# A change to a kernel

A Trainium2 kernel in raw Bass. Each change is traced through the code before it is run; then its result is given, and at the end why.

## The inputs

From the reference program:

~~~python
kernel_name = 'mk_gnn_preln_d2_gnn_r8_2a121a'
~~~

The reference program's inputs, by name, type and shape:

~~~text
x: float32 [1250, 512]
src: int32 [40000]
dst: int32 [40000]
edge_attr_64: float32 [40000, 64]
edge_weight: float32 [40000]
L0_gnn_W1: float32 [1088, 512]
L0_gnn_b1: float32 [512]
L0_gnn_W2: float32 [512, 512]
L0_gnn_b2: float32 [512]
L0_gnn_W3: float32 [1024, 512]
L0_gnn_b3: float32 [512]
L0_gnn_W4: float32 [512, 512]
L0_gnn_b4: float32 [512]
L0_gnn_gamma: float32 [512]
L0_gnn_beta: float32 [512]
L1_gnn_U: float32 [512, 64]
L1_gnn_s: float32 [64]
L1_gnn_Vt: float32 [64, 512]
L1_gnn_bias: float32 [512]
~~~

## The kernel

This version passes the check below. Parts that the changes do not touch are left out, as marked.

~~~python
import concourse.bass as bass
from concourse import mybir
from concourse.alu_op_type import AluOpType as ALU
from contextlib import ExitStack
F32 = mybir.dt.float32
F32R = mybir.dt.float32r
I32 = mybir.dt.int32
ACT = mybir.ActivationFunctionType
AX = mybir.AxisListType
P = 128
H = 512
KC = H // P
N = 1250
NCH = -(-N // P)
NP = NCH * P
NTAIL = N - (NCH - 1) * P
E = 40000
SUB = 4
G = SUB * P
NG = -(-E // G)
FULL = E // G
ETAIL = E - FULL * G
ED = 64
R = 64
WIN = 32
LN_EPS = 1e-5
XMAX = 20.0
SQ = 2.0 ** 32
LNSQ = 32 * 0.6931471805599453
HALF = [(0, 64), (64, 128)]
ZERO_DMAS = 5
M_EARLY = 6
TA = 4
TB = 3
BATCH = [(0, 2), (2, 5), (5, NCH)]
NBLK = [(0, 512), (512, 512), (1024, 256)]
NPAIR = N // 2 + 1
Q = 4
QC = NP // Q
HALFN = NP // 2
EQ = 8
EC = NP // EQ
EWIN = 16
KEYS = EQ * EWIN
HSUB = SUB // 2
SBLK = [(0, HALFN // 2), (HALFN // 2, NPAIR - HALFN // 2)]
BLK = [range(0, 4), range(4, 8), range(8, NCH)]
# ... lines 48 to 54 stand in the diff
    def __add__(self, n):
        return At(self.reg, self.const + n)
    def val(self, mult=1, add=0):
        c = self.const * mult + add
        return c if self.reg is None else self.reg * (2 * SUB * mult) + c
    def group(self, mult=1, add=0):
        c = self.const // SUB * mult + add
        return c if self.reg is None else self.reg * (2 * mult) + c
    def pair(self, mult, add=0):
        c = self.const // (2 * SUB) * mult + add
        return c if self.reg is None else self.reg * mult + c
    @property
    def j(self):
        return self.const % SUB
    @property
    def par(self):
        return self.const // SUB % 2
    def has(self, n):
        return self.reg is not None or 0 <= self.const < n
def slots(eng, first, head, tail, last, step):
    for s in range(first, head):
        step(At(None, s))
    with eng.Fori(head // (2 * SUB), tail // (2 * SUB)) as i:
        for k in range(2 * SUB):
            step(At(i, k))
    for s in range(tail, last):
        step(At(None, s))
class Work:
    def __init__(self):
        self.of = {}
    def on(self, engine):
        def keep(program):
            self.of[engine] = program
        return keep
def stages(nc, wide_i, known, prologue, edge_narrow, edge_general, node, conv_general, final):
    def run(engine, e):
        prologue.of[engine](e)
        known(e)
        span = e.value_load(wide_i[0:1, 0:1], min_val=0, max_val=NP)
        with e.If(span < WIN):
            edge_narrow.of[engine](e)
        with e.Else():
            edge_general.of[engine](e)
        node.of[engine](e)
        with e.If(span > WIN - 1):
            conv_general.of[engine](e)
        final.of[engine](e)
    with nc.Block() as blk:
        @blk.vector
        def _(e):
            run("vector", e)
        @blk.gpsimd
        def _(e):
            run("gpsimd", e)
        @blk.scalar
        def _(e):
            run("scalar", e)
        @blk.sync
        def _(e):
            run("sync", e)
        @blk.tensor
        def _(e):
            run("tensor", e)
class Chain:
    def __init__(self, s, s_gather, s_go):
        self.s, self.s_gather, self.s_go = s, s_gather, s_go
        self.n = self.g = 0
    def run(self, engine, e, steps, t=0):
        total_n = sum(by for who, by, _ in steps if who != "gather")
        total_g = sum(by for who, by, _ in steps if who == "gather")
        n, g, after_gather = self.n, self.g, False
        for who, by, step in steps:
# ... lines 127 to 150 left out
def gnn_two_layers(nc, x, src_idx, dst_rows, src_cols, dst_cols, eaT, ew_cols, W1, b1, W2, b2, W3, b3, W4, b4,
# ... lines 152 to 179 left out
    with ctx:
        pst, sb, _ = scope()
# ... lines 182 to 237 left out
            e.wait_ge(q_w3, 16)
            e.tensor_copy(W3h[:], W3raw[:]).then_inc(s_w3x, 1)
            e.wait_ge(s_w3x, 1)
            e.tensor_tensor(W3l[:], W3raw[:], W3h[:], ALU.subtract).then_inc(s_w3x, 1)
        def xpart(e, b, f):
            n0, w = BLK[b][0] * P, len(BLK[b]) * P
            if b == 0 and f == 0:
                e.wait_ge(s_w3x, 2)
            if b:
                e.wait_ge(s_t, KC * (b - 1) + f + 1)
            for c in range(KC):
                for wt, a in ((W3h, nTh), (W3h, nTl), (W3l, nTh)):
                    e.matmul(pu[f][:, 0:w], wt[:, c, f * P:(f + 1) * P], a[:, c, n0:n0 + w],
                             start=c == 0 and wt is W3h and a is nTh, stop=False, skip_group_check=True)
        est, sb, _ = scope()
        base_b = sb("base_b", [P, NG, 4])
        base_i = sb("base_i", [1, 3 * NG], I32)
        W2h = sb("W2h", [P, KC, H], F32R)
        W2raw, W2l = twice(sb, "W2l", [P, KC, H])
        b2b = sb("b2b", [P, H])
        iota_q = sb("iota_q", [P, EC])
        iota_k = sb("iota_k", [P, KEYS])
        scol8 = sb("scol8", [P, NG * SUB])
        kcol = sb("kcol", [P, NG * SUB])
        wcol_hl = sb("wcol_hl", [P, NG * SUB, 2], F32R)
        xg = [sb("xg0", [P, SUB, H], F32R), xg1]
        zero = sb("zero", [P, H])
        ident_r = sb("ident_r", [P, P], F32R)
        idx = [sb(f"idx{i}", [P, SUB], I32) for i in range(2)]
        ea = [sb(f"ea{i}", [P, G]) for i in range(2)]
        db = [sb(f"db{i}", [64, G], I32) for i in range(2)]
        q_z = sem("q_z")
        q_in = [sem(f"e_in{i}") for i in range(2)]
        q_ix = [sem(f"e_ix{i}") for i in range(2)]
        q_ga = [sem(f"e_ga{i}") for i in range(2)]
        eaW2 = sb("eaW2", [P, H], F32R)
        eaW1 = [sb(f"eaW1_{i}", [P, H], F32R) for i in range(2)]
        def zero_agg(e, i):
            e.dma_start(agg_d[i * NP // ZERO_DMAS:(i + 1) * NP // ZERO_DMAS, :].rearrange("(p c) n -> p c n", p=P),
                        zero[:].rearrange("p (c n) -> p c n", c=1).to_broadcast([P, 2, H])).then_inc(q_z, 16)
        def zero_m(e, i, landed):
            e.dma_start(M_d[i * P * EQ:(i + 1) * P * EQ, :].rearrange("(p r b) n -> p r (b n)", p=P, b=2),
                        zero[:, 0:2 * EC].rearrange("p (r n) -> p r n", r=1).to_broadcast([P, EQ // 2, 2 * EC]))\
             .then_inc(landed, 16)
        def newton(e, link, var, r, t):
            link(e.tensor_tensor(t, r, r, ALU.mult))
            link(e.tensor_tensor(t, t, var, ALU.mult))
            link(e.tensor_scalar(t, t, -0.5, 1.5, ALU.mult, ALU.add))
            link(e.tensor_tensor(r, r, t, ALU.mult))
        st, sb1, ps1 = scope()
        with st:
            xs = sb1("xs", [P, NCH, H])
            hs = xs
            w1raw, w1l = twice(sb1, "w1l", [P, 2 * KC, H])
            wcraw = sb1("wcraw", [P, H])
            b1b = sb1("b1b", [P, H])
            dsti = sb1("dsti", [NG, G], I32)
            dcoli = sb1("dcoli", [P, NG * SUB], I32)
            scoli = sb1("scoli", [P, NG * SUB], I32)
            scolf = sb1("scolf", [P, NG * SUB])
            rem = sb1("rem", [P, NG * SUB])
            wcol = sb1("wcol", [P, NG * SUB])
            win = sb1("win", [NG, 4])
            mx = sb1("mx", [NG, 2])
            span = sb1("span", [NG, 3])
            far = sb1("far", [1, 5])
            iota_i = sb1("iota_i", [P, WIN], I32)
            iota_qi = sb1("iota_qi", [P, EC], I32)
            iop_i = sb1("iop_i", [P, 1], I32)
            stats = sb1("stats", [P, NCH, 6])
            mv = sb1("mv", [P, NCH, 2])
            var = sb1("var", [P, NCH])
            lnv = sb1("lnv", [P, NCH])
            tmp = sb1("tmp", [P, NCH])
            tb = [sb1(f"tb{i}", [P, H]) for i in range(TB)]
            sb1("room", [P, 160])
            tbh = [sb1(f"tbh{i}", [P, H], F32R) for i in range(TB)]
            tbl = [sb1(f"tbl{i}", [P, H], F32R) for i in range(TB)]
            ps1("spare")
            pT = [ps1(f"pT{i}") for i in range(2)]
            pA = [ps1(f"pA{i}") for i in range(2)]
            pB = [ps1(f"pB{i}") for i in range(TB)]
            q_x = [sem(f"q_x{i}") for i in range(len(BATCH))]
            q_dst = sem("q_dst")
            q_col = sem("q_col")
            q_w1 = [sem(f"q_w1_{i}") for i in range(2)]
            q_w2 = sem("q_w2")
            q_b1 = sem("q_b1")
            q_b2 = sem("q_b2")
            q_win = sem("q_win")
            q_winb = sem("q_winb")
            q_sa = [sem(f"q_sa{i}") for i in range(TA)]
            q_sb = [sem(f"q_sb{i}") for i in range(TB)]
            c_g = Line(sem("c_g"))
            c_v = Line(sem("c_v"))
            c_a = sem("c_a")
            c_hT = sem("c_hT")
            c_tr = sem("c_tr")
            c_hi = sem("c_hi")
            c_lo = sem("c_lo")
            c_A = sem("c_A")
            c_B = sem("c_B")
            c_ta = sem("c_ta")
            c_tb = sem("c_tb")
            c_pad = sem("c_pad")
            v = {}
            prologue = Work()
            def a_stored(e):
                for i in range(TA):
                    e.wait_ge(q_sa[i], 16 * len(range(i, NCH, TA)))
            def b_stored(e, n=NCH):
                for i in range(TB):
                    e.wait_ge(q_sb[i], 32 * len(range(i, n, TB)))
            def store_b(e, c):
                i = c % TB
                if c == 0:
                    e.wait_ge(q_b1, 16)
                e.wait_ge(c_B, c + 1)
                if c >= TB:
                    e.wait_ge(q_sb[i], 32 * (c // TB))
                e.tensor_tensor(tb[i][:], pB[i][:, :], b1b[:], ALU.add).then_inc(c_tb, 1)
                e.wait_ge(c_tb, 3 * c + 1)
                e.tensor_copy(tbh[i][:], tb[i][:]).then_inc(c_tb, 1)
                e.wait_ge(c_tb, 3 * c + 2)
                e.tensor_tensor(tbl[i][:], tb[i][:], tbh[i][:], ALU.subtract).then_inc(c_tb, 1)
            def evac(e, c):
                i = c % 2
                e.wait_ge(c_tr, c + 1)
                e.activation(nTh[:, :, c * P:(c + 1) * P], pT[i][:, :].rearrange("p (k n) -> p k n", k=KC),
                             ACT.Copy).then_inc(c_hi, 1)
                if c >= 1:
                    store_a(e, c - 1)
            def store_a(e, c):
                i = c % TA
                e.wait_ge(c_A, c + 1)
                if c >= TA:
                    e.wait_ge(q_sa[i], 16 * (c // TA))
                e.activation(ta[i][:], pA[c % 2][:, :], ACT.Copy).then_inc(c_ta, 1)
            @prologue.on("vector")
            def _(e):
                def link(ins):
                    c_v.inc(ins)
                    e.wait_ge(c_v.sem, c_v.n)
                def later():
                    e.wait_ge(c_v.sem, c_v.n)
                def variances(i):
                    c0, c1 = BATCH[i]
                    e.wait_ge(q_x[i], (16, 16, 32)[i])
                    for c in range(c0, c1):
                        c_v.inc(e.bn_stats(stats[:, c, :], xs[:, c, :]))
# ... lines 388 to 441 left out
                def bases():
# ... lines 443 to 452 left out
                    link(e.tensor_scalar(far[0:1, 3:4], far[0:1, 3:4], float(BROWS * P - WIN), float(NP), ALU.is_gt, ALU.mult))
# ... lines 454 to 535 left out
            def _(e):
                e.wait_ge(c_g.sem, 4)
                def table(c, half, bank):
                    n = 0
                    for a, w, part in ((nTh, w1h, "w1h"), (nTl, w1h, None), (nTh, w1l, "w1l")):
                        if part and c == 0:
                            e.wait_ge(c_v.sem, v[part, half])
                        if half == 0 and a is nTl:
# ... lines 544 to 614 left out
                    rows = slice(c * P, (c + 1) * P)
                    e.wait_ge(c_tb, 3 * c + 3)
                    e.dma_start(Bh_d[rows, :], tbh[c % TB][:].bitcast(F32)).then_inc(q_sb[c % TB], 16)
                    e.dma_start(Bl_d[rows, :], tbl[c % TB][:].bitcast(F32)).then_inc(q_sb[c % TB], 16)
            def settled(e):
                e.wait_ge(c_B, NCH)
                e.wait_ge(c_ta, NCH)
                e.wait_ge(c_tb, 3 * NCH)
                a_stored(e)
                b_stored(e)
                e.wait_ge(q_z, 16 * (ZERO_DMAS + M_EARLY))
                e.wait_ge(q_b2, 16)
                for i in range(2):
                    e.wait_ge(q_in[i], 48)
                    e.wait_ge(q_ga[i], 64)
        e_narrow, e_general, node, c_general, final = (Work() for _ in range(5))
        with est:
            edge_narrow(e_narrow, scope, sem, locals())
            edge_general(e_general, scope, sem, locals())
        xst, sb, _ = scope()
        with xst:
            x1 = sb("x1", [P, NCH, H])
            S = sb("S", [P, NCH, R])
            sel = sb("sel", [P, H], F32R)
            s_sum = sem("k_sum")
            q_v = sem("k_v")
            s_bhl = sem("s_bhl")
            node_stage(node, scope, sem, locals())
            conv_general(c_general, scope, sem, locals())
            final_stage(final, sem, locals())
        stages(nc, wide_i, lambda e: e.wait_ge(c_v.sem, v["wide"]), prologue, e_narrow, e_general, node, c_general, final)
def edge_narrow(work, scope, sem, k):
    ident, iota_w, iota_p, base_b, base_i, drel = (k[n] for n in ("ident", "iota_w", "iota_p", "base_b", "base_i", "drel"))
    W2h, W2l, b2b, eaW2, eaW1 = (k[n] for n in ("W2h", "W2l", "b2b", "eaW2", "eaW1"))
    iota_q, iota_k, scol8, kcol, wcol_hl, q_z, M_d = (
        k[n] for n in ("iota_q", "iota_k", "scol8", "kcol", "wcol_hl", "q_z", "M_d"))
    ident_r, ev, mev, load_w3, load_ag, split_w3x, xpart, s_fin, s_agg = (
        k[n] for n in ("ident_r", "ev", "mev", "load_w3", "load_ag", "split_w3x", "xpart", "s_fin", "s_agg"))
    load_v3, zero_m = k["load_v3"], k["zero_m"]
    xg, idx, ea, db, q_in, q_ix, q_ga = (k[n] for n in ("xg", "idx", "ea", "db", "q_in", "q_ix", "q_ga"))
    b_stored, store_b, q_b2, c_ta, c_tb = (k[n] for n in ("b_stored", "store_b", "q_b2", "c_ta", "c_tb"))
    A_d, Bh_d, Bl_d, agg_d, eaT, src_idx, dst_rows = (k[n] for n in ("A_d", "Bh_d", "Bl_d", "agg_d", "eaT", "src_idx", "dst_rows"))
    PRE_AHEAD = 5
    ACT_MSG = 1
    DVE_PRE = 4
    DVE_MSG = 2
    SEG_LAG = 3
    PREP_AHEAD = (9, 8, 6)
    GATHER_AHEAD = {2: (10, (0,)), 3: (9, (1,)), 0: (8, (2,)), 1: (7, (3,))}
    EV_LAG = 7
    ACC_LAG = 8
    ONE_LAG = 2
    ACCS = 2
    MBUF = 2 * SUB
    ADJ_AHEAD = 1
    ADJ_EV_LAG = 4
    ADJ_LAG = {2: (6, 0), 0: (8, 1)}
    BACK = 2
    FIRST, LOOP0 = -10, 16
    LOOP1 = 4 * FULL - 16
    LAST = 4 * NG + EV_LAG + 2
    PRES = 4 * NG
    MSGS = 4 * FULL + 1
    assert (LOOP1 - LOOP0) % 8 == 0 and G * FULL + ETAIL == E and 0 < ETAIL <= P
    st, sb, ps = scope()
    with st:
        M1 = [sb(f"M1_{i}", [P, G], F32R) for i in range(2)]
        M2 = [sb(f"M2_{i}", [P, G], F32R) for i in range(2)]
        hTh = [sb(f"hTh{i}", [P, KC, G], F32R) for i in range(2)]
        hTl = [sb(f"hTl{i}", [P, KC, G], F32R) for i in range(2)]
        rp = [sb(f"rp{i}", [P, G]) for i in range(2)]
# ... lines 686 to 691 stand in the diff
        bp = [ps(f"bp{i}") for i in range(2)]
        pm = ps("pm")
        bm = [ps(f"bm{i}") for i in range(4)]
        bs = ps("bs")
        start_bank = bp + [pm, bs]
        start_r = rp + rm
        start_t = tp + tm[0:2]
        q_win = [sem(f"e_win{i}") for i in range(2)]
        q_acc = sem("e_acc")
        s_go = sem("e_go")
        s_prep = sem("e_prep")
        s_oh = sem("e_oh")
        s_pre = sem("e_pre")
        s_msg = sem("e_msg")
        s_seg = sem("e_seg")
        a_pre = sem("a_pre")
        v_sq = sem("v_sq")
        a_msg = sem("a_msg")
        v_pre = sem("v_pre")
        g_pre = sem("g_pre")
        s_ealow = sem("e_ealow")
        v_msg = sem("v_msg")
        v_bias = sem("v_bias")
        a_ev = sem("a_ev")
        v_adj = sem("v_adj")
        s_adj = sem("e_adj")
        a_adj = sem("a_adj")
        q_adj = sem("e_adjq")
        q_zlate = sem("e_zlate")
        s_ev = sem("e_ev")
        ORDER = [(0, 0), (1, 0), (0, 2), (2, 0), (0, 3), (1, 2), (3, 0), (1, 3), (2, 2), (2, 3), (3, 2), (3, 3)]
        def first(u):
            return u.reg is None and u.const < SUB
        def second(u):
            return u.reg is None and SUB <= u.const < SUB + 2
        def pick(u, start, steady):
            return start[u.const] if first(u) else steady[u.const % 2]
        def free(u):
            return u.val(2, 1 - 2 * SUB) if second(u) else u.val(2, 1 - 2 * BACK)
        def exps(u, k):
            if first(u):
                return ORDER.index((u.const, k)) + 1
            return u.val(3, {0: 1, 2: 2, 3: 3}[k])
        def tail(u):
            return u.reg is None and u.const >= 4 * FULL
        def wait(e, s, val):
            if not (isinstance(val, int) and val < 1):
                e.wait_ge(s, val)
        def rows(e, p, b):
            e.dma_start(eaW1[p][0:32, :].bitcast(F32), Bh_d[bass.ds(b, WIN), :]).then_inc(q_win[p], 16)
            e.dma_start(eaW1[p][32:64, :].bitcast(F32), Bl_d[bass.ds(b, WIN), :]).then_inc(q_win[p], 16)
        def copy(e, p, n):
            e.dma_start(M1[p][64:128, 0:n].bitcast(F32), M2[p][64:128, 0:n].bitcast(F32)).then_inc(q_win[p], 16)
        @work.on("sync")
        def _(e):
            def inputs(u):
                p, n = u.par, ETAIL if tail(u) else G
                wait(e, q_ga[p], u.pair(64, 0))
                e.dma_start(idx[p][:], src_idx[bass.ds(u.group(), 1), :, :].rearrange("a p s -> (a p) s"))\
                 .then_inc(q_ix[p], 16)
                wait(e, s_ealow, u.group(1, -1))
                for a, b in HALF:
                    e.dma_start(ea[p][a:b, 0:n], eaT[:, bass.ds(u.group(G), n)]).then_inc(q_in[p], 16)
                e.dma_start(db[p][:, 0:n], dst_rows[bass.ds(u.group(), 1), 0:n].to_broadcast([64, n]))\
                 .then_inc(q_in[p], 16)
            def window(u):
                p, n = u.par, ETAIL if tail(u) else G
                b = e.value_load(base_i[0:1, bass.ds(u.group(3), 1)], min_val=0, max_val=NP - WIN)
                wait(e, s_pre, u.val(1, -4))
                rows(e, p, b)
                e.wait_ge(s_prep, u.group(2, 1))
                copy(e, p, n)
            def loads(u):
                inputs(u)
                window(u)
            e.wait_ge(s_pre, 1)
            inputs(At(None, 8))
            for i in range(M_EARLY, NCH):
                zero_m(e, i, q_zlate)
            b_stored(e)
            window(At(None, 8))
            loads(At(None, 12))
            with e.Fori(2, FULL // 2) as i:
                loads(At(i, 0))
                loads(At(i, 4))
            load_w3(e)
            loads(At(None, 4 * FULL))
            e.wait_ge(s_pre, 4 * FULL)
            load_v3(e)
            e.wait_ge(q_acc, 16 * ACCS * EARLY[0])
            load_ag(e, 0)
            e.wait_ge(q_acc, 16 * ACCS * EARLY[1])
        @work.on("gpsimd")
        def _(e):
            def gather(u, ts):
                p, r = u.par, ETAIL if tail(u) else P
                if 0 in ts:
                    e.wait_ge(q_ix[p], u.pair(16, 16))
                    wait(e, s_pre, u.val(1, -4))
                e.sem_inc(s_go, 1)
                for t in ts:
                    e.indirect_dma_start(out=xg[p][0:r, t, :].bitcast(F32), out_offset=None, in_=A_d,
                                         in_offset=bass.IndirectOffsetOnAxis(ap=idx[p][0:r, t:t + 1], axis=0))\
# ... lines 795 to 801 stand in the diff
                e.tensor_tensor(hTl[p][:, j, 0:w], pick(u, start_t, tp)[:, 0:w], hTh[p][:, j, 0:w], ALU.subtract)\
                 .then_inc(g_pre, 1)
            def base(u):
                return e.value_load(base_i[0:1, bass.ds(u.group(3), 1)], min_val=0, max_val=NP - WIN)
            def accumulate(u, a, b):
                if a == 0:
                    e.wait_ge(s_ev, u.group(1, 1))
                wait(e, q_acc, u.group(16 * ACCS, 16 * a))
                if a:
                    e.sem_inc(s_go, 1)
                e.dma_start(agg_d[bass.ds(b, WIN), :], ev[u.par][a * WIN:(a + 1) * WIN, :], accum_op=ALU.add)\
                 .then_inc(q_acc, 16)
            def adjacency(u, half):
                b = e.value_load(base_i[0:1, bass.ds(u.group(3, 1 + half), 1)], min_val=0, max_val=NP - EWIN)
                if half == 0:
                    e.wait_ge(a_adj, u.group(1, 1))
                wait(e, q_adj, u.group(32, 16 * half))
                if half:
                    e.sem_inc(s_go, 1)
                e.dma_start(M_d[bass.ds(b * EQ, KEYS), :], mev[u.par][:, half * EC:(half + 1) * EC], accum_op=ALU.add)\
                 .then_inc(q_adj, 16)
            def step(s):
                if (s + DVE_PRE).has(PRES):
                    low(s + DVE_PRE)
                if s.j in GATHER_AHEAD:
                    ahead, ts = GATHER_AHEAD[s.j]
                    u = s + ahead
                    if u.reg is None and u.const == 4 * FULL:
                        ts = tuple(t for t in ts if t == 0)
                    if s.reg is None and s.const in (-2, -1):
                        ts = (0, 1) if s.const == -1 else ()
                    if ts and u.has(MSGS) and not (u.reg is None and u.const < 2 * SUB):
                        gather(u, ts)
                q = s + -ACC_LAG
                if q.j == 1 and q.has(4 * FULL):
                    if q.reg is None and q.const == 1:
                        e.wait_ge(q_z, 16 * (ZERO_DMAS + M_EARLY))
                    held[0] = base(q)
                    accumulate(q, 0, held[0])
                if s.j in ADJ_LAG:
                    lag, half = ADJ_LAG[s.j]
                    if (s + -lag).has(4 * FULL):
                        if half == 0 and s.reg is None and s.const == lag:
                            e.wait_ge(q_z, 16 * (ZERO_DMAS + M_EARLY))
                            e.wait_ge(q_zlate, 16 * (NCH - M_EARLY))
                        adjacency(s + -lag, half)
                if q.j == 3 and q.has(4 * FULL):
                    accumulate(q, 1, held[0])
            held = [None]
            slots(e, FIRST, LOOP0, LOOP1, LAST, step)
            held[0] = base(At(None, 4 * FULL))
            accumulate(At(None, 4 * FULL), 0, held[0])
            adjacency(At(None, 4 * FULL), 0)
            e.wait_ge(q_acc, 16 * (ACCS * FULL + 1))
            e.wait_ge(q_adj, 16 * (2 * FULL + 1))
            e.sem_inc(s_agg, 1)
        @work.on("tensor")
        def _(e):
            def gathered(u):
                j, p, w, bank = u.j, u.par, ETAIL if tail(u) else G, pick(u, start_bank, bp)
                if not first(u):
                    e.wait_ge(v_pre, free(u))
                if j == 0:
                    e.wait_ge(q_ga[p], u.pair(64, 16 if tail(u) else 64))
                for t in range(SUB if w == G else 1):
                    r = min(P, w)
                    e.matmul(bank[:, t * P:t * P + r].bitcast(F32R), xg[p][0:r, t, j * P:(j + 1) * P], ident_r[0:r, 0:r],
                             start=t == 0, stop=False, is_transpose=True, skip_group_check=True)
            def products(u):
                j, p, w, bank = u.j, u.par, ETAIL if tail(u) else G, pick(u, start_bank, bp)
                if j == 0:
                    e.wait_ge(q_win[p], u.pair(48, 48))
# ... lines 874 to 878 left out
            def msg(u):
# ... lines 880 to 882 left out
                for c in range(KC):
                    if j == 0:
                        e.wait_ge(g_pre, u.val(1, c + 1))
                    for a, w in ((hTh, W2h), (hTl, W2h), (hTh, W2l)):
                        last = e.matmul(bank[0:r, :], a[p][:, c, j * P:j * P + r], w[:, c, :], start=False,
                                        stop=c == KC - 1 and w is W2l, skip_group_check=True)
                last.then_inc(s_msg, 1)
            def adjacency(u):
                i, r, half = u.const % 2, ETAIL if tail(u) else P, pm[:, u.j // HSUB * EC:(u.j // HSUB + 1) * EC]
                if u.j == 0:
                    wait(e, a_adj, u.group())
                e.wait_ge(v_adj, u.val(2, 2))
                e.matmul(half, khl[i][0:r, 0, :], so[i][0:r, :], start=u.j % HSUB == 0, stop=False, skip_group_check=True)
                e.matmul(half, khl[i][0:r, 1, :], so[i][0:r, :], start=False, stop=u.j % HSUB == HSUB - 1 or tail(u),
                         skip_group_check=True).then_inc(s_adj, 1)
            def seg(u):
                p, last, r = u.par, tail(u), ETAIL if tail(u) else P
                n = 1 if last else SUB
                first = u + (1 - n)
# ... lines 902 to 904 left out
                for j in range(n):
                    m = e.matmul(bs[j * WIN:(j + 1) * WIN, :], oh[p][0:r, j, :], tm[(first.const + j) % MBUF][0:r, :],
                                 start=True, stop=True)
                m.then_inc(s_seg, 1)
            def step(s):
                if (s + PRE_AHEAD).has(PRES):
                    gathered(s + PRE_AHEAD)
                    products(s + PRE_AHEAD)
                if s.has(MSGS):
                    msg(s)
                    adjacency(s)
                q = s + -SEG_LAG
                if (q.j == SUB - 1 and q.has(4 * FULL)) or (q.reg is None and q.const == 4 * FULL):
                    seg(q)
                if s.reg is None and s.const in (MSGS, MSGS + 1):
                    xpart(e, 0, s.const - MSGS)
            e.wait_ge(c_tb, 3 * (NCH - 2) + 1)
            for j in range(SUB):
                gathered(At(None, j))
            for j in range(SUB):
                products(At(None, j))
# ... lines 926 to 928 left out
            e.wait_ge(v_msg, MSGS)
            e.wait_ge(a_adj, NG)
        @work.on("scalar")
        def _(e):
            def pre_chain(u, k):
                w = ETAIL if tail(u) else G
                t = pick(u, start_r, rp)[:, 0:w]
                if k == 0:
                    if not first(u):
# ... lines 938 to 946 left out
            def msg_chain(m, k):
                r = ETAIL if tail(m) else P
                t = rm[m.const % 2][0:r, :]
# ... lines 950 to 961 left out
            def adjacency(u):
                e.wait_ge(s_adj, u.val(1, 1 if tail(u) else SUB))
                wait(e, q_adj, u.group(32, -32))
                n = EC if tail(u) else 2 * EC
                e.activation(mev[u.par][:, 0:n], pm[:, 0:n], ACT.Copy).then_inc(a_adj, 1)
# ... lines 967 to 970 left out
            def step(s):
                u, m, q, g = s + PRE_AHEAD, s + -ACT_MSG, s + -EV_LAG, s + -ADJ_EV_LAG
                for pre, k in ((1, 0), (0, 0), (0, 1), (1, 2), (0, 2), (1, 3), (0, 3)):
                    if pre and u.has(PRES):
                        pre_chain(u, k)
                    if not pre and m.has(MSGS):
                        msg_chain(m, k)
                    if not pre and k == 0 and g.j == 0 and g.has(MSGS):
                        adjacency(g)
                    if not pre and k == 0 and q.j == 0 and q.has(4 * FULL):
# ... lines 981 to 986 left out
            b_stored(e, BROWS)
            rows(e, 0, b[0])
            rows(e, 1, b[1])
            for j, k in ORDER:
                pre_chain(At(None, j), k)
            slots(e, SUB - PRE_AHEAD, LOOP0, LOOP1, LAST, step)
        @work.on("vector")
        def _(e):
            def prep(u, k):
                p, n, gs = u.par, ETAIL if tail(u) else G, bass.ds(u.group(), 1)
                if k == 0:
                    e.wait_ge(q_in[p], u.pair(48, 48))
                    wait(e, s_pre, u.val(1, -4))
                    e.tensor_copy(M2[p][:, 0:n], ea[p][:, 0:n]).then_inc(s_prep, 1)
                elif k == 2:
                    e.wait_ge(s_prep, u.group(2, 1))
                    e.tensor_tensor(M2[p][0:64, 0:n], ea[p][0:64, 0:n], M2[p][0:64, 0:n], ALU.subtract)\
                     .then_inc(s_ealow, 1)
                else:
                    e.tensor_scalar(M1[p][0:64, 0:n], db[p][:, 0:n], base_b[0:64, gs, 0], iota_p[0:64, :],
                                    ALU.subtract, ALU.is_equal).then_inc(s_prep, 1)
            def onehot(u):
                n = 1 if tail(u) else SUB
                wait(e, s_seg, u.group(1, -1))
                e.tensor_tensor(oh[u.par][:, 0:n, :],
                                iota_w[:].rearrange("p (s w) -> p s w", s=1).to_broadcast([P, n, WIN]),
                                drel[:, bass.ds(u.val(), n)].rearrange("p (s w) -> p s w", w=1).to_broadcast([P, n, WIN]),
                                ALU.is_equal).then_inc(s_oh, 1)
            def square(u):
                w = ETAIL if tail(u) else G
                t = pick(u, start_r, rp)[:, 0:w]
                e.wait_ge(a_pre, exps(u, 0))
                e.scalar_tensor_tensor(t, t, 2.0 * SQ, t, ALU.add, ALU.mult).then_inc(v_sq, 1)
            def pre(u, k):
                w, p, j = ETAIL if tail(u) else G, u.par, u.j
                t = pick(u, start_t, tp)[:, 0:w]
                if k == 0:
                    e.wait_ge(a_pre, exps(u, 3))
                    if not first(u):
                        e.wait_ge(g_pre, u.val(1, 1 - SUB if second(u) else -1))
                    e.scalar_tensor_tensor(t, pick(u, start_r, rp)[:, 0:w], 1.0, pick(u, start_bank, bp)[:, 0:w],
                                           ALU.subtract, ALU.mult).then_inc(v_pre, 1)
                    return
                e.wait_ge(v_pre, u.val(2, 1))
                if j == 0:
                    wait(e, s_msg, u.val(1, -4))
                e.tensor_copy(hTh[p][:, j, 0:w], t).then_inc(v_pre, 1)
            def msg(m):
                r = ETAIL if tail(m) else P
                wait(e, s_seg, m.group(1, -1))
                e.wait_ge(a_msg, m.val(4, 4))
                e.scalar_tensor_tensor(tm[m.const % MBUF][0:r, :], rm[m.const % 2][0:r, :], 1.0, bm[m.j][0:r, :],
                                       ALU.subtract, ALU.mult).then_inc(v_msg, 1)
            def bias(m):
                e.wait_ge(v_msg, m.val(1, 1))
                e.tensor_copy(bm[m.j][:, :], b2b[:]).then_inc(v_bias, 1)
            def adjacency(u):
                i, r, c = u.const % 2, ETAIL if tail(u) else P, bass.ds(u.val(), 1)
                wait(e, s_adj, u.val(1, -1))
                e.tensor_scalar(so[i][0:r, :], iota_q[0:r, :], scol8[0:r, c], None, ALU.is_equal).then_inc(v_adj, 1)
                e.scalar_tensor_tensor(khl[i][0:r, :, :],
                                       iota_k[0:r, :].rearrange("p (a k) -> p a k", a=1).to_broadcast([r, 2, KEYS]),
                                       kcol[0:r, c],
                                       wcol_hl[0:r, c, :].rearrange("p a (h k) -> p (a h) k", k=1).bitcast(F32)
                                       .to_broadcast([r, 2, KEYS]), ALU.is_equal, ALU.mult).then_inc(v_adj, 1)
            def evac(u):
                n = ACCS * WIN
                if tail(u):
                    e.wait_ge(s_seg, u.group(1, 1))
                    wait(e, q_acc, u.group(16 * ACCS, -16 * ACCS))
                    e.tensor_copy(ev[u.par][0:WIN, :], bs[0:WIN, :]).then_inc(s_ev, 1)
                    return
                e.wait_ge(a_ev, u.group(1, 1))
                e.tensor_tensor(ev[u.par][:], bs[n:2 * n, :], ev[u.par][:], ALU.add).then_inc(s_ev, 1)
            def step(s):
                u, m, v, f = s + DVE_PRE, s + -DVE_MSG, s + PRE_AHEAD, s + -(DVE_MSG + 1)
                if u.has(PRES):
                    pre(u, 0)
                if v.has(PRES):
                    square(v)
                if u.has(PRES):
                    pre(u, 1)
                if s.reg is None and s.const == 0:
                    prep(At(None, 2 * SUB), 0)
                for k in range(3):
# ... lines 1072 to 1085 stand in the diff
                    evac(q)
                if s.reg is None and s.const == MSGS - 3:
                    split_w3x(e)
            def biases(j):
# ... lines 1090 to 1112 stand in the diff
            for j in range(1, SUB):
                pre(u[j], 0)
                pre(u[j], 1)
            square(u[4])
            b_stored(e)
            slots(e, 0, LOOP0, LOOP1, LAST, step)
def edge_general(work, scope, sem, k):
    A_d, Bh_d, Bl_d, agg_d, eaT, src_cols, dst_cols, W1, W2, b2, dcol, ident, row_bcast = (
        k[n] for n in ("A_d", "Bh_d", "Bl_d", "agg_d", "eaT", "src_cols", "dst_cols", "W1", "W2", "b2", "dcol",
                       "ident", "row_bcast"))
    q_z, load_w3, load_ag, split_w3x, xpart, s_fin, s_agg = (
        k[n] for n in ("q_z", "load_w3", "load_ag", "split_w3x", "xpart", "s_fin", "s_agg"))
    load_v3, zero_m, settled, store_b = k["load_v3"], k["zero_m"], k["settled"], k["store_b"]
    st, sb, ps = scope()
    with st:
        idx_all = sb("g_idx_all", [P, 2, NG * SUB], I32)
        idx = sb("g_idx", [P, 2], I32)
        xa = sb("g_xa", [P, H])
        xb = sb("g_xb", [P, 2, H])
        ea = sb("g_ea", [ED, P])
        we = sb("g_we", [ED, H])
        w2 = sb("g_w2", [P, KC, H])
        b2b = sb("g_b2b", [P, H])
        rho = sb("g_rho", [P, H])
        t = sb("g_t", [P, H])
        tT = sb("g_tT", [P, KC, P])
        iota_i = sb("g_iota_i", [P, NP], I32)
        iota_n = sb("g_iota_n", [P, NP])
        oh = sb("g_oh", [P, NP])
        agg = sb("g_agg", [P, NCH, H])
        px, pT = ps("g_px"), ps("g_pT")
        pa = [ps(f"g_pa{i}") for i in range(NCH // 2)]
        q_k = sem("g_k")
        q_agg = sem("g_out")
        q_zrest = sem("g_zrest")
        s_out = sem("g_done")
        chain = Chain(sem("g_s"), sem("g_ga"), sem("g_go"))
        def one(op, *args, **kw):
            return lambda e, s: op(e)(*args, **kw).then_inc(s, 1)
        def mish():
            act = lambda e: e.activation
            return [("scalar", 1, one(act, rho[:], xa[:], ACT.Exp)),
                    ("scalar", 1, one(act, rho[:], rho[:], ACT.Square, bias=SQ, scale=SQ)),
                    ("scalar", 1, one(act, rho[:], rho[:], ACT.Ln, bias=0.5, scale=0.5 / (SQ * SQ))),
                    ("scalar", 1, one(act, rho[:], rho[:], ACT.Exp, scale=-1.0)),
                    ("vector", 1, one(lambda e: e.scalar_tensor_tensor, t[:], rho[:], 1.0, xa[:], ALU.subtract, ALU.mult))]
        def setup(e, s):
            e.wait_ge(q_k, 5 * 16)
            e.tensor_copy(iota_n[:], iota_i[:]).then_inc(s, 1)
            e.tensor_scalar(w2[:], w2[:], -1.0, None, ALU.mult).then_inc(s, 1)
            e.memset(agg[:], 0.0).then_inc(s, 1)
            e.memset(xa[:], 0.0).then_inc(s, 1)
        start = [("gpsimd", 1, one(lambda e: e.iota, iota_i[:], pattern=[[1, NP]], base=0, channel_multiplier=0)),
                 ("vector", 4, setup)]
        def subtile(i, r):
            def copy_idx(e, s):
                e.tensor_copy(idx[:], idx_all[:, :, bass.ds(i, 1)].rearrange("p a b -> p (a b)")).then_inc(s, 1)
            def gather(e, s):
                for dst, tab, col in ((xa[0:r, :], A_d, 0), (xb[0:r, 0, :], Bh_d, 1), (xb[0:r, 1, :], Bl_d, 1)):
                    e.indirect_dma_start(out=dst, out_offset=None, in_=tab, in_offset=bass.IndirectOffsetOnAxis(
                        ap=idx[0:r, col:col + 1], axis=0)).then_inc(s, 16)
            def load_ea(e, s):
                e.dma_start(ea[:, 0:r], eaT[:, bass.ds(i * P, r)]).then_inc(s, 16)
            def transposes(e, s):
                for c in range(KC):
                    last = e.transpose(pT[:, c * P:(c + 1) * P], t[:, c * P:(c + 1) * P], ident[:])
                last.then_inc(s, 1)
            def messages(e, s):
                for c in range(KC):
                    last = e.matmul(px[:, :], tT[:, c, :], w2[:, c, :], start=c == 0, stop=c == KC - 1)
                last.then_inc(s, 1)
            def products(half):
# ... lines 1185 to 1276 left out
    st, sb, _ = scope()
# ... lines 1278 to 1803 left out
def conv_general(work, scope, sem, k):
    S, Sh_d, Sl_d, src_cols, dst_cols, ew_cols, sums, s_sum = (
        k[n] for n in ("S", "Sh_d", "Sl_d", "src_cols", "dst_cols", "ew_cols", "sums", "s_sum"))
    st, sb, ps = scope()
    with st:
# ... lines 1809 to 1862 left out
        def subtile(i, r, first=False, last=False):
# ... lines 1864 to 1879 left out
            def onehot(e, s):
                e.tensor_scalar(so[0:r, :], iota_n[0:r, 0:NPAIR], scol[0:r, bass.ds(i, 1)], None, ALU.is_equal)\
                 .then_inc(s, 1)
            def scatter(e, s):
                for odd in range(2):
                    for b, (c0, w) in enumerate(SBLK):
                        m = e.matmul(pc[odd][b][:, 0:w], ghl[0:r, odd, :], so[0:r, c0:c0 + w], start=first, stop=last,
                                     skip_group_check=True)
                m.then_inc(s, 1)
            return [("vector", 1, copy_idx), ("gather", 32, gather), ("vector", 1, add), ("vector", 2, weigh),
                    ("vector", 1, hi), ("vector", 1, lo), ("vector", 1, onehot), ("tensor", 1, scatter)]
        def program(engine, e):
            prelude(engine, e)
            chain.n = chain.g = 0
            chain.run(engine, e, subtile(0, P, first=True))
# ... lines 1895 to 2011 left out
~~~

## The check

Each version is built for the chip and then run in the instruction-level simulator with its race detector on. The run must end, and the outputs must be finite and agree with the reference within bounds. A version can fail by a data race, a semaphore race, a deadlock, NaN or inf, wrong values, a read of memory that it has not written, or a refusal by the build. The simulator fills memory that was never written with NaN and refuses most reads of bytes that still belong to an earlier tile.

## Change 1, to the kernel above

~~~diff
--- before.py
+++ after.py
@@ -48,7 +48,7 @@
 NB = len(BLK)
 MSPLIT = [2, 4, 4]
 EARLY = [64, 75]
-BROWS = 6
+BROWS = 4
 class At:
     def __init__(self, reg, const):
         self.reg, self.const = reg, const
@@ -686,6 +686,7 @@
         rm = [sb(f"rm{i}", [P, H]) for i in range(2)]
         tp = [sb(f"tp{i}", [P, G]) for i in range(2)]
         tm = [sb(f"tm{i}", [P, H]) for i in range(MBUF)]
+        sb("room2", [P, 32])
         oh = [sb(f"oh{i}", [P, SUB, WIN]) for i in range(2)]
         so = [sb(f"so{i}", [P, EC], F32R) for i in range(2)]
         khl = [sb(f"khl{i}", [P, 2, KEYS], F32R) for i in range(2)]
@@ -795,7 +796,7 @@
                      .then_inc(q_ga[p], 16)
             def low(u):
                 w, p, j = ETAIL if tail(u) else G, u.par, u.j
-                if first(u):
+                if first(u) or (u.reg is None and u.const == SUB):
                     e.wait_ge(v_pre, u.val(2, 2))
                 else:
                     e.wait_ge(v_adj, u.val(2, 2 * (ADJ_AHEAD - DVE_PRE + 1)))
@@ -1072,14 +1073,14 @@
                     g = s + PREP_AHEAD[k]
                     if g.j == 0 and g.has(4 * NG):
                         prep(g, k)
-                if (s + ADJ_AHEAD).has(MSGS):
+                if (s + ADJ_AHEAD).has(MSGS) and not (s.reg is None and s.const == 0):
                     adjacency(s + ADJ_AHEAD)
                 if f.has(MSGS - SUB):
                     bias(f)
                 if m.has(MSGS):
                     msg(m)
                 h = s + -ONE_LAG
-                if h.j == 0 and h.has(MSGS):
+                if h.j == 0 and h.has(MSGS) and not (h.reg is None and h.const <= SUB):
                     onehot(h)
                 q = s + -(EV_LAG + 2)
                 if q.j == 0 and q.has(MSGS):
@@ -1090,23 +1091,30 @@
                 e.tensor_copy(bm[j][:, :], b2b[:]).then_inc(v_bias, 1)
             for c in range(NCH):
                 store_b(e, c)
-                if c in (1, 2, 3):
-                    prep(At(None, 0), c - 1)
-                if c in (4, 5, 6):
-                    prep(At(None, SUB), c - 4)
-                if c == 7:
+                if c == 0:
                     e.wait_ge(q_b2, 16)
                     e.wait_ge(c_ta, NCH)
                     biases(0)
-                if c == 8:
+                if c == 1:
                     biases(1)
-            biases(2)
-            adjacency(At(None, 0))
-            biases(3)
+                if c in (1, 2, 3):
+                    prep(At(None, 0), c - 1)
+                if c == 2:
+                    onehot(At(None, 0))
+                if c in (4, 5, 6):
+                    prep(At(None, SUB), c - 4)
+                if c == 4:
+                    onehot(At(None, SUB))
+                if c == 5:
+                    adjacency(At(None, 0))
+                if c == 7:
+                    adjacency(At(None, 1))
             u = [At(None, j) for j in range(SUB + 1)]
             square(u[0])
             square(u[1])
+            biases(2)
             square(u[2])
+            biases(3)
             pre(u[0], 0)
             pre(u[0], 1)
             square(u[3])
~~~

### Trace

1. The diff, hunk by hunk.
 - `BROWS` 6→4: used in `b_stored(e, BROWS)` on the scalar queue and in the `far` threshold.
 - `room2` [P, 32]: 128 bytes, moves `oh`, `so`, `khl` up.
 - `low(u)`: u = 4 now waits on `v_pre` in place of `v_adj`.
 - Vector `step`: skips `adjacency(1)` at s = 0 and `onehot` for h = 0 and 4.
 - Vector start: `biases(0)` and `biases(1)` move to c = 0 and 1, with the `q_b2` and `c_ta` waits. `onehot(0)`, `onehot(4)`, `adjacency(0)`, `adjacency(1)` enter the `store_b` loop at c = 2, 4, 5, 7. `biases(2)` and `biases(3)` follow `square(u[1])` and `square(u[2])`.

2. BROWS. With 4, `b_stored` waits `q_sb[0]` ≥ 32·2 = 64 (c = 0, 3), `q_sb[1]` ≥ 32 and `q_sb[2]` ≥ 32. Can a later store meet 64 early? The store of c = 6 needs `store_b(6)`, which itself waits `q_sb[0]` ≥ 64. For c = 4, `store_b(4)` waits `q_sb[1]` ≥ 32; c = 5 is alike. Each threshold is therefore a full DMA count. Four tiles cover rows 0..511. `float(BROWS * P - WIN)` = 480 sends a base above 480 to a span of at least NP, so the general path. A base of 480 reads rows 480..511, inside tile 3. Both uses follow the constant.

3. Which bytes does the early `onehot` write? `oh` used to be written at step 2, after `b_stored(e)`. Now `onehot(At(None, 0))` runs at c = 2, with `tb`, `tbh`, `tbl` of the earlier scope still live. The total has to be formed in bytes per partition from the common scope start.
 - Prologue: xs 20480; w1raw/w1l as one buffer 16384 → 36864; wcraw → 38912; b1b → 40960; dsti → 43008; five of 79·4·4 = 1264 → 49328; win 16, mx 8, span 12, far 20 → 49384; iota_i 128, iota_qi 640, iop_i 4 → 50156; stats 240, mv 80, var, lnv, tmp 40 each → 50596. tb 3·2048 → 56740; room 640 → 57380; tbh → 63524; tbl → 69668.
 - Narrow: M1, M2 → 8192; hTh 16384 → 24576; hTl → 40960; rp → 45056; rm → 49152; tp → 53248; tm 8·2048 → 69632; room2 → 69760; oh 1024 → 70784; so 1280 → 72064; khl 2048 → 74112.
 Without `room2`, `oh[0]` at 69632 would cut 36 bytes into `tbl[2]`; with it, `oh` starts 92 bytes after `tbl` ends.

4. Does alignment undo that? If each tensor were rounded to 32 bytes, tbl would end at 69952 and `oh` at 69760 would overlap it. The existing `room` gives a hint: `tm[1]` ends at 57344 and must stay below `tbh`. Packed, that takes 604 bytes after tb, and 640 were given; rounded, only 320 would be needed. The size fits a packed allocator. The allocator and `twice` are not printed, so this remains a risk.

5. `onehot` waits. For u = 0 and 4, `wait(e, s_seg, u.group(1, -1))` has values −1 and 0, both skipped, as before. `oh[0]` and `oh[1]` are distinct. `s_oh` counts 1 and 2 come in the same order. The next one, h = 8, waits `s_seg` ≥ 1. The skip test needs `h.reg is None and h.const <= SUB`, so loop trips (reg set) and tail slots still call it. One per group holds. `drel` and `iota_w` are written in the prologue; their writing lines are left out. Both the old and the new place follow all of the vector prologue, and the `store_b` waits between do not name `c_v`.

6. `adjacency` counts. adjacency(0) and (1) raise `v_adj` to 4 inside the loop. For u = 1, `wait(e, s_adj, u.val(1, -1))` is 0, skipped, and so[1], khl[1] are fresh. At s = 0 it is skipped; s = 1 gives adjacency(2), waiting `s_adj` ≥ 1. Nothing is doubled or missed. `so` starts at 70784, above tbl even under 32-byte rounding.

7. Who used `v_adj` as a stand-in? `low(u)` waits `2u − 4`. For u = 4 this is 4, now met before `pre(4, 1)` writes `hTh[1][:, 0]`. The hunk waits `v_pre` ≥ 10: pre(0..3) give 8, pre(4,0) 9, pre(4,1) 10. For u = 5 the wait is `v_adj` ≥ 6, from adjacency(2) at s = 1, issued after pre(5,1); this is the former rule, unchanged. pre(4,0) needs `g_pre` ≥ 1, from low(0), so no cycle forms at u = 4.

8. PSUM. If the outer scope holds no bank, the prologue maps spare, pT0, pT1, pA0, pA1, pB0, pB1, pB2 onto bp0, bp1, pm, bm0, bm1, bm2, bm3, bs. `biases(0)` writes bm0 = pA0 and `biases(1)` bm1 = pA1. `e.wait_ge(c_ta, NCH)` means ten scalar evacuations are complete, hence every A matmul too. Tensor work on pB0..2 lies in other banks, so no collision. `biases(2)` writes bm2 = pB0, last read by `store_b(9)`, whose later waits on `c_tb` show that read complete; bm3 = pB1 was last read by `store_b(7)`. `v_bias` still rises in the order 0, 1, 2, 3.

9. Could `biases(2)` after `square(u[1])` deadlock? square(0) and square(1) wait `a_pre` ≥ 1 and 2; square(2) waits 4. The scalar's first exponentials need products of the start banks, gathered rows and windows. The tensor issues `gathered` and `products` for j = 0..3 before its first msg, so a bias wait in msg comes after them. Lines 926-928 are left out. No printed edge closes a loop.

10. Could the `c_ta` wait at c = 0 deadlock? At that point only `store_b(0)` has run. TB = 3, so B(3) needs `store_b(0)`, B(4) `store_b(1)`. If the tensor interleaved A(c) and B(c), A(5) would follow B(4), and `c_ta` could never reach 10: a certain hang. If every A comes first, nothing depends on vector stores. Lines 544-614 hold the order. The printed part: `table(c, half, bank)` waits for weights per half only at c = 0, and has a branch for half 0 with `nTl`, whose body is left out. A program with A over all c first, then B, fits that, and fits B not being drained until the vector's edge stage. The same question covers the queue that sends A stores: it must not put B stores before A(5). It also covers the `q_b2` load, waited at c = 0 rather than 7. These orders are not printed.

11. Weighing. The printed counts, banks and ordering all close. The riskiest new write is `onehot(At(None, 0))` beside `tbl`, closed by `sb("room2", [P, 32])` under packed allocation. The main doubt is the early `e.wait_ge(c_ta, NCH)`, a hang only if A and B tables are interleaved; a race on `tbl` comes second. The forecast is a pass.

Verdict before the run: it passes the check (chance of passing: 77 in 100).

### Result

The version read memory that it had not written, or went out of bounds.

~~~text
RuntimeError: Attempt to read data for sbuf tensor tbl2 (id: 91) accessed memory that's potentially conflicting with
  - oh0 (line 161, 
~~~

## Trying a fix

Step 4 names it as its risk: with each tensor rounded to 32 bytes, `tbl2` ends at 69952 while `oh0` starts at 69760. `room2` of 128 bytes is 192 short; it has to hold 320. The message is cut after `oh0 (line 161,`.

~~~diff
--- before.py
+++ after.py
@@ -687,5 +687,5 @@
         tp = [sb(f"tp{i}", [P, G]) for i in range(2)]
         tm = [sb(f"tm{i}", [P, H]) for i in range(MBUF)]
-        sb("room2", [P, 32])
+        sb("room2", [P, 80])
         oh = [sb(f"oh{i}", [P, SUB, WIN]) for i in range(2)]
         so = [sb(f"so{i}", [P, EC], F32R) for i in range(2)]
~~~

At 80 words `oh0` starts at 69952, where the rounded `tbl2` ends, and `so` and `khl` lie above it. The early `onehot` stays. The message likely shows that the `c_ta` wait was passed, since `onehot` follows it. Two risks remain: the 192 added bytes may exceed the space left beside the unprinted outer tensors, and a later fault may have been hidden. Chance of passing: 83 in 100.

The patched version passed the check.

The run confirms that 320 bytes clear the reported overlap, that the added 192 fit, and that the `c_ta` wait at c = 0 does not hang; the patched version was not run on a chip. Of roundings of each size to a power of two, only 32 bytes fits both runs: 16 would end `tbl2` at 69728, below 69760, and 64 would end it at 70144, above 69952. The allocator and `twice` are not printed, so the layout rests on lines left out. The patch cures the fault and adds no order. It gives up only 192 bytes per partition in the narrow scope; the early one-hots stay. The forecast's reading about `c_ta` rested on issue order, and its space doubt on tensors left out.

## Why change 1 failed

The deciding rule is that sizes are rounded up to 32 bytes per partition. It is inferred from the two runs, 128 bytes failing and 320 passing, since packed sums leave a gap in both. Before the change the one-hot came after `b_stored(e)`, so `tbl` was retired before `oh` was written.

A chip would be harmed (not run): `store_b(5)` and `store_b(8)` rewrite `tbl[2]`, so the first 48 floats of each `oh[0]` row are lost before `seg` reads them. The store of `tbl[2]` to `Bl_d` for c = 2 is the other side: `onehot(At(None, 0))` does not wait for `q_sb[2]`, so that DMA may read one-hot values. Stores to `Bl_d` are the only printed reads of `tbl`, and a read of `tbl2` is what the message reports.

The trace in hindsight. Step 4 went wrong. It computed the overlap that is the fault, then preferred packing because "The size fits a packed allocator". The 640 bytes of `room` satisfy both readings, so they could not decide between them: packed needs 604, rounded needs 320. The safety of the early `onehot(At(None, 0))` hung on a 92-byte margin, although fifteen prologue tensors before `tb` have sizes that are not multiples of 32 bytes: `dcoli`, `scoli`, `scolf`, `rem`, `wcol`, `win`, `mx`, `span`, `far`, `iop_i`, `stats`, `mv`, `var`, `lnv`, `tmp`.

Step 3 has the packed sums right, but its conclusion that `oh` starts 92 bytes after `tbl` ends is false under rounded sizes. It also did not follow `store_b(5)` and `store_b(8)`, which rewrite `tbl[2]` after `onehot(At(None, 0))` and show that this overlap is fatal.

Step 11 counted the `onehot(At(None, 0))` write as closed by `sb("room2", [P, 32])` "under packed allocation", a condition that does not hold, and ranked the early `e.wait_ge(c_ta, NCH)` above the overlap. The patched version keeps that wait and its run ended, so that doubt did not materialise.

To carry over. When a write is moved ahead of the wait that retired an overlapping scope's tensors, compute both scopes' addresses with every size rounded up to 32 bytes, and do not call a gap safe if it holds only under packing.
